# A change to a kernel

A Trainium2 kernel in raw Bass. Each change is traced through the code before it is run; then its result is given, and at the end why.

## The inputs

From the reference program:

~~~python
kernel_name = 'mk_gnn_resnorm_d4_gnn_r32_4dd994'
~~~

The reference program's inputs, by name, type and shape:

~~~text
x: float32 [3125, 64]
src: int32 [103125]
dst: int32 [103125]
edge_attr_3: float32 [103125, 3]
edge_attr_64: float32 [103125, 64]
L0_gnn_W: float32 [64, 128]
L0_gnn_attn_l: float32 [2, 64]
L0_gnn_attn_r: float32 [2, 64]
L0_gnn_bn_gamma: float32 [64]
L0_gnn_bn_beta: float32 [64]
L1_gnn_W_fc: float32 [256, 64]
L1_gnn_mu: float32 [4, 3]
L1_gnn_inv_sigma: float32 [4, 3]
L1_gnn_bias: float32 [64]
L3_gnn_W: float32 [64, 64]
L3_gnn_att_src: float32 [64]
L3_gnn_att_dst: float32 [64]
L3_gnn_bias: float32 [64]
~~~

## The kernel

This version passes the check below. Parts that the changes do not touch are left out, as marked.

~~~python
from contextlib import ExitStack
import concourse.bass as bass
from concourse import mybir
F32 = mybir.dt.float32
I32 = mybir.dt.int32
I16 = mybir.dt.int16
BF16 = mybir.dt.bfloat16
ALU = mybir.AluOpType
ACT = mybir.ActivationFunctionType
AX = mybir.AxisListType.X
N = 3125
E = 103125
D = 64
P = 128
J = 810
EP = P * J
NP = 125
NK = N // NP
G = 18
U = 5
NG = J // G
IT = NG // U
BIG = 1e37
EPS = 1e-5
SLOPE = 0.2
ROWW = [132, 256, 64, 66]
UNITS = [2, 4, 1, 1]
CORRW = [132, 64, 64, 66]
CH = [65, 64, 64, 65]
CHUNKS = [(0, 6), (6, 13), (13, 19), (19, 25)]
C = [0, 2, 4, 4]
GP = [G - c for c in C]
AHEAD = [0, 1, 1, 2]
LOTS = 5
LB = NK // LOTS
DVE_LOTS = [0, 3, 4, 4]
DRING = 5
class Step:
    def __init__(self, eng, sem):
        self.eng, self.sem, self.total, self.local, self.it, self.per = eng, sem, 0, 0, None, 0
    def link(self, ins):
        ins.then_inc(self.sem, 1)
        self.local += 1
        if self.it is None:
            self.total, self.local = self.total + 1, 0
            self.eng.wait_ge(self.sem, self.total)
        else:
            self.eng.wait_ge(self.sem, self.it * self.per + (self.total + self.local))
    def enter(self, it, per):
        self.it, self.per, self.local = it, per, 0
    def leave(self, iterations):
        assert self.local == self.per, (self.local, self.per)
        self.total += iterations * self.per
        self.it, self.local = None, 0
def gnn(nc, x, src, src_t, dst, attr3, attr64, w0, attn_l, attn_r, gamma, beta,
        w1, mu, inv_sigma, bias1, w3, att_src, att_dst, bias3, out):
    with ExitStack() as ctx:
        def sb(name, shape, dt=F32):
            return ctx.enter_context(nc.sbuf_tensor(name, shape, dt))
        def dram(name, shape, dt=F32):
            return nc.dram_tensor(name, shape, dt, kind="Internal").ap()
        def sem(name):
            return ctx.enter_context(nc.semaphore(name))
# ... lines 64 to 70 left out
        ring = ring_big[:, 0:U * G * 65].rearrange("p (s j f) -> p s j f", s=U, j=G)
# ... lines 72 to 74 left out
        wz = sb("wz", [P, 4, 65 * (G + 1)])
# ... lines 76 to 81 left out
        dec = dec_run[:, 0:2, :]
# ... lines 83 to 85 left out
        RROW = 2 * G * 132
# ... lines 87 to 89 left out
        def hot(l, i):
            n = LB * C[l] * P // 2
            if l == 1:
                space, o = (before_loops, i * n) if i < 3 else (rows_big, 2 * G * 256 + (i - 3) * n)
            else:
                space, o = rows_big, 2400 + i * n
            return space[0:NP, o:o + n].bitcast(BF16).rearrange("p (b e) -> p b e", b=LB)
        ends = rows_big[0:NP, 0:NK * 256]
        er_mx = sb("er_mx", [P, 2 * J + 2 * (J + 1)])
# ... lines 99 to 103 left out
        keep = sb("keep", [P, J])
        gauss = sb("gauss", [P, 4, J])
        dot = sb("dot", [P, 2, G])
        def spare(l):
            return er_mx[0:NP, :] if l == 1 else gauss[0:NP, :, :].rearrange("p k j -> p (k j)")
        def split(l):
            return spare(l)[:, 0:NK * 96].bitcast(BF16).rearrange("p (k t f) -> p k t f", k=NK, t=3)
        def srow16(l, slot):
            n = C[l] * 65
            o = slot % U % 3 * n
            return xw[:, :, :].rearrange("p k f -> p (k f)")[:, o:o + n].bitcast(I16).rearrange("p (c e) -> p c e", c=C[l])[:, :, 0:P]
        def srow32(l):
            if l == 1:
                return spare(1)[:, NK * 96:NK * 96 + C[1] * P].bitcast(I32)
            return er[0:NP, 1, 0:C[l] * P].bitcast(I32)
        logit = sb("logit", [P, 2, G])
        wexp_in = sb("wexp_in", [P, U, 2, 2, G])
        wexp = sb("wexp", [P, U, 2, 2, G])
        idx = sb("idx", [P, U, G], I32)
        dst_i = sb("dst_i", [P, J + 1], I32)
# ... lines 124 to 163 left out
        att3 = sb("att3", [D, 2])
        vecs = sb("vecs", [P, 6, D])
        feat_b = sb("feat_b", [NP, 4, D])
        mu_b = sb("mu_b", [P, 12])
        inv_b = sb("inv_b", [P, 12])
        mi_b = sb("mi_b", [P, 12])
        carry_t = sb("carry_t", [P, 4, P + 1])
        mc = sb("mc", [P, 2, P + 1])
        cexp_in = sb("cexp_in", [P, 2, 2, P])
        cexp = sb("cexp", [P, 2, 2, P])
        tail_s = sb("tail_s", [P, 2, P])
        carry = sb("carry", [P, 256])
        st = sb("st", [NP, 12, NK])
        bn = sb("bn", [NP, 3, D])
        parts = prod_tail[0:NP, :].rearrange("p (c f) -> p c f", f=D)
        eps = sb("eps", [P, 1])
        zero = sb("zero", [P, 1])
        nexp_in = sb("nexp_in", [NP, 3, 2, NK])
        nexp = sb("nexp", [NP, 3, 2, NK])
        loop_logit = sb("loop_logit", [NP, NK])
        pt = [ctx.enter_context(nc.psum_tensor(f"pt{i}", [P, 512], F32)) for i in range(2)]
        pa = [ctx.enter_context(nc.psum_tensor(f"pa{i}", [P, 512], F32)) for i in range(4)]
        pb = [ctx.enter_context(nc.psum_tensor(f"pb{i}", [P, 512], F32)) for i in range(2)]
        dve_step = sem("dve_step")
        preset, dst_loaded, w_loaded, x_loaded, attr3_loaded = (sem(n) for n in (
            "preset", "dst_loaded", "w_loaded", "x_loaded", "attr3_loaded"))
        iota_done, total_ready, ident_ready = sem("iota_done"), sem("total_ready"), sem("ident_ready")
        dstf_ready, dst_stored, cross_ready = sem("dstf_ready"), sem("dst_stored"), sem("cross_ready")
        drow = [sem(f"drow{i}") for i in range(DRING)]
        drow_used, starts_ready, starts_stored, next_loaded, put_ready = (sem(n) for n in (
            "drow_used", "starts_ready", "starts_stored", "next_loaded", "put_ready"))
        zero_ready, zeroed, diag_ready, rows_bcast = (sem(n) for n in (
            "zero_ready", "zeroed", "diag_ready", "rows_bcast"))
        wt_psum, wt_copied, att_ready, vec_psum, vec_ready = (sem(n) for n in (
            "wt_psum", "wt_copied", "att_ready", "vec_psum", "vec_ready"))
        gauss_in, gauss_sq, gauss_sum, gauss_ready = (sem(n) for n in (
            "gauss_in", "gauss_sq", "gauss_sum", "gauss_ready"))
        ern_ready, ern_stored, er_first_in, er_put, er_loaded = (sem(n) for n in (
            "ern_ready", "ern_stored", "er_first_in", "er_put", "er_loaded"))
        x_ready, x_stored, sel_ready, negc_psum = (sem(n) for n in (
            "x_ready", "x_stored", "sel_ready", "negc_psum"))
# ... lines 205 to 209 left out
        w_ready = {l: sem(f"w_ready{l}") for l in (0, 3)}
        dec_ready = [sem(f"dec_ready{l}") for l in range(4)]
        scanned = [sem(f"scanned{l}") for l in range(4)]
        rows_copied = [sem(f"rows_copied{l}") for l in range(4)]
        row_free = [[sem(f"row_free{l}_{r}") for r in range(2)] for l in range(4)]
        tail_ready, tails_t, exp_in, exp_ready, carry_scanned, carry_back, carry_ready = (sem(n) for n in (
            "tail_ready", "tails_t", "exp_in", "exp_ready", "carry_scanned", "carry_back", "carry_ready"))
        corr_psum, corr_copied = sem("corr_psum"), sem("corr_copied")
        ends_in = [sem(f"ends_in{c}") for c in range(len(CHUNKS))]
        proj_read = sem("proj_read")
        agg_ready, agg_t, agg_tc, proj_done, stat_ready, stat_sum, sqrt_in, sqrt_out = (sem(n) for n in (
            "agg_ready", "agg_t", "agg_tc", "proj_done", "stat_ready", "stat_sum", "sqrt_in", "sqrt_out"))
        out_stored = sem("out_stored")
        split_ready = {l: sem(f"split_ready{l}") for l in (1, 2, 3)}
        srow_loaded = {l: sem(f"srow_loaded{l}") for l in (1, 2, 3)}
        srow_ready = {l: sem(f"srow_ready{l}") for l in (1, 2, 3)}
        hot_ready = {l: sem(f"hot_ready{l}") for l in (1, 2, 3)}
        hot_diff = {l: sem(f"hot_diff{l}") for l in (1, 2, 3)}
        hot_made = {l: sem(f"hot_made{l}") for l in (1, 2, 3)}
        hot_used = {l: sem(f"hot_used{l}") for l in (1, 2, 3)}
        filled = {l: sem(f"filled{l}") for l in (1, 2, 3)}
        assert NG == U * IT and J == G * NG
        def wz3(k, ch=65):
            return wz[:, k, :].rearrange("p (f j) -> p f j", f=65)[:, 0:ch, :]
        def dec3(k, ch=65):
            return dec[:, k, :].rearrange("p (f j) -> p f j", f=65)[:, 0:ch, :]
        def run3(k, ch=65):
            return run[:, k, :].rearrange("p (f j) -> p f j", f=65)[:, 0:ch, :]
        def row_slot(l, r):
            w = ROWW[l]
            return rows_big[:, r * G * w:(r + 1) * G * w].rearrange("p (j c) -> p j c", c=w)
        def run_store(l, g):
            return run_tab[l][0:EP, :].rearrange("(p j) c -> p j c", j=J)[:, bass.ds(g * G, G), :]
        def bank_blocks(l):
            per = 512 // CORRW[l]
            return [(b, min(b + per, NK)) for b in range(0, NK, per)]
        def chunk_of(k):
            return next(c for c, (b0, b1) in enumerate(CHUNKS) if b0 <= k < b1)
        ROUNDS = [sum(len(bank_blocks(m)) for m in range(l)) for l in range(5)]
        NPROJ = [1, 2, 0, 1]
        PROJ_READS = [0, len(CHUNKS), 2 * len(CHUNKS), 2 * len(CHUNKS)]
        SOFT = (0, 3)
        BATCHES, BATCH0 = [], []
        for l in range(4):
# ... lines 254 to 261 left out
        COPIES = [2, 1, 1, 2]
        CREDIT = [4, 2, 1, 2]
        ROW_USES = [(0, 3), (0, 2), (1, 3), (1, 2), (2, 3)]
        def fetch_bank(c):
            return (pa + pb)[c]
        def rows_in(l):
            return 16 * (IT * sum(GP[:l]) + GP[l])
        def agg_of(l):
            if l == 1:
                return ends[:, :].rearrange("p (k c) -> p k c", k=NK)
            w = 128 if l == 0 else 64
            return wz[0:NP, :, :].rearrange("p a c -> p (a c)")[:, 0:NK * w].rearrange("p (k c) -> p k c", k=NK)
        block = ctx.enter_context(nc.Block())
        @block.sync
        def _(sp):
            def load_indices(l, g, s):
                sp.wait_ge(slot_free[l], g + 1)
                sp.dma_start(idx[:, s, :], src.rearrange("(p j) -> p j", j=J)[:, bass.ds(g * G, G)]
                             ).then_inc(idx_loaded[s], 16)
                if l == 0:
                    sp.dma_start(bond[:, s, :],
                                 attr64.rearrange("(p j) f -> p (j f)", j=J)[:, bass.ds(g * (G * D), G * D)]
                                 ).then_inc(bond_loaded[s], 16)
            dst2 = dst.rearrange("(p j) -> p j", j=J)
# ... lines 286 to 318 left out
            def store_er():
                sp.dma_start(er_tab.rearrange("(p k) h -> p k h", k=NK), er_n[:, :, :]).then_inc(ern_stored, 16)
            def load_er(n):
                sp.wait_ge(er_put, 16 * NK * n)
                sp.dma_start(er_raw, er_edges[0:EP, :].rearrange("(p j) h -> p j h", j=J)).then_inc(er_loaded, 16)
# ... lines 324 to 361 left out
        def _(pool):
# ... lines 363 to 369 left out
            def fetch_dst_rows():
                pool.wait_ge(dst_stored, 16)
                pool.wait_ge(cross_ready, 1)
                for k in range(NK):
                    if k >= DRING:
                        pool.wait_ge(drow_used, k - DRING + 1)
                    nc.gpsimd.indirect_dma_start(
                        drows[:, k % DRING, :], None, dst_rows,
                        bass.IndirectOffsetOnAxis(ap=bound_i[:, k:k + 1], axis=0)).then_inc(drow[k % DRING], 16)
            def gather_group(l, loads, s):
                pool.wait_ge(idx_loaded[s], loads + 16 * IT * l)
                nc.gpsimd.nop(nofuse=True)
                for j in range(GP[l]):
                    nc.gpsimd.indirect_dma_start(
                        ring[:, s, j, 0:D], None, x_tab[l],
                        bass.IndirectOffsetOnAxis(ap=idx[:, s, j:j + 1], axis=0)).then_inc(gathered[s], 16)
            def scatter_er(n):
                pool.wait_ge(ern_stored, 16 * n)
                if n == 1:
                    pool.wait_ge(put_ready, 1)
                    pool.wait_ge(zeroed, 80)
                for k in range(NK):
                    nc.gpsimd.indirect_dma_start(
                        er_edges, bass.IndirectOffsetOnAxis(ap=put_i[:, k:k + 1], axis=0),
                        er_n[:, k, :], None).then_inc(er_put, 16)
                nc.gpsimd.indirect_dma_start(
                    er_first[:, :], None, er_tab,
                    bass.IndirectOffsetOnAxis(ap=dst_i[:, 1:2], axis=0)).then_inc(er_first_in, 16)
            for l in range(4):
                if l > 0:
                    pool.wait_ge(x_stored, 16 * l)
                if l in SOFT:
                    gather_group(l, 16, 0)
                    if l == 0:
# ... lines 404 to 406 left out
                    for s in range(2 if l == 0 else 1, U):
                        gather_group(l, 16, s)
                with nc.gpsimd.Fori(1 if l in SOFT else 0, IT) as it:
                    for s in range(U):
                        gather_group(l, it * 16 + 16, s)
                pool.wait_ge(row_free[l][0], 16 * (3 * IT + 1))
                pool.wait_ge(row_free[l][1], 16 * (2 * IT + 1))
                for k in range(NK):
                    nc.gpsimd.indirect_dma_start(
                        ends[:, k * ROWW[l]:(k + 1) * ROWW[l]], None, run_tab[l],
                        bass.IndirectOffsetOnAxis(ap=end_i[:, k:k + 1], axis=0)).then_inc(ends_in[chunk_of(k)], 16)
        @block.scalar
        def _(act):
            act.wait_ge(w_loaded, 16 * 15)
            nc.scalar.mul(wst0h[:, :], wst0[:, :], 0.5).then_inc(wt_copied, 1)
            act.wait_ge(wt_psum, 1)
            nc.scalar.copy(w0t[:, :], pb[0][:, 0:D]).then_inc(wt_copied, 1)
            nc.scalar.copy(w3t[:, :], pb[0][0:D, D:2 * D]).then_inc(wt_copied, 1)
            nc.scalar.copy(wst1[:, :, :], pb[0][:, 2 * D:4 * D].rearrange("p (a o) -> p a o", a=2)
                           ).then_inc(wt_copied, 1)
            nc.scalar.copy(w1t[:, :, :], pb[0][0:D, 4 * D:8 * D].rearrange("p (k o) -> p k o", k=4)).then_inc(wt_copied, 1)
            act.wait_ge(vec_psum, 1)
            nc.scalar.copy(vecs[:, :, :], pb[1][:, 0:6 * D].rearrange("p (v f) -> p v f", v=6)).then_inc(vec_ready, 1)
            act.wait_ge(gauss_in, 1)
            act.wait_ge(attr3_loaded, 16)
            for k in range(4):
                if k >= 2:
                    act.wait_ge(gauss_sum, k - 1)
                for d in range(3):
                    nc.scalar.activation(squares[:, k % 2, d, :], pseudo[:, :, d], ACT.Square,
                                         bias=mi_b[:, 3 * k + d:3 * k + d + 1],
                                         scale=inv_b[:, 3 * k + d:3 * k + d + 1]).then_inc(gauss_sq, 1)
            act.wait_ge(gauss_sum, 4)
            nc.scalar.activation(gauss[:, :, :], gauss[:, :, :], ACT.Exp, scale=-0.5).then_inc(gauss_ready, 1)
            def decays(l, g, s):
                act.wait_ge(scanned[l], g * UNITS[l] + 1)
                if l in SOFT:
                    for h in range(UNITS[l]):
                        nc.scalar.copy(dec3(h)[:, :, 1:G + 1],
                                       wexp[:, s, 1, h:h + 1, :].broadcast_to([P, 65, G])).then_inc(dec_ready[l], 1)
                else:
                    flag = keep if l == 1 else neg
                    nc.scalar.copy(dec3(s % 2, D)[:, :, 1:G + 1],
                                   flag[:, bass.ds(g * G, G)].rearrange("p (a j) -> p a j", a=1)
                                   .broadcast_to([P, D, G])).then_inc(dec_ready[l], 1)
            def store_rows(l, g, it, s):
                before, per = ROW_USES[s]
                units, ch, stride = UNITS[l], CH[l], ROWW[l] // UNITS[l]
                slot = row_slot(l, s % 2)
                act.wait_ge(row_free[l][s % 2], it * (16 * per) + 16 * (before + 1))
                for k in range(units):
                    act.wait_ge(scanned[l], g * units + (k + 2))
                    nc.scalar.copy(slot[:, :, k * stride:k * stride + ch],
                                   run3(k % 2, ch)[:, :, 1:G + 1].rearrange("p f j -> p j f")
                                   ).then_inc(rows_copied[l], 1)
                    if l in SOFT:
                        nc.scalar.copy(slot[:, :, k * stride + 65:k * stride + 66],
                                       mxv[:, k, bass.ds(g * G + 1, G)].rearrange("p (j a) -> p j a", a=1)
                                       ).then_inc(rows_copied[l], 1)
                act.wait_ge(rows_copied[l], g * (units * COPIES[l]) + (units * COPIES[l] + CREDIT[l]))
                act.dma_start(run_store(l, g), slot).then_inc(row_free[l][s % 2], 16)
            def load_srow(l, n):
                act.dma_start(srow32(l), src_t[bass.ds(n * G + GP[l], C[l]), :].rearrange("c e -> (c e)")
                              .partition_broadcast(NP)).then_inc(srow_loaded[l], 16)
            def convert_srow(l, n, slot):
                act.wait_ge(srow_loaded[l], n * 16 + 16)
                act.wait_ge(hot_ready[l], n * DVE_LOTS[l] + DVE_LOTS[l])
                nc.scalar.copy(srow16(l, slot), srow32(l).rearrange("p (c e) -> p c e", c=C[l])
                               ).then_inc(srow_ready[l], 1)
                act.wait_ge(srow_ready[l], n + 1)
                if not isinstance(n, int) or n + 1 < NG:
                    load_srow(l, n + 1)
            def hot_lots(l, n, slot):
                for i in range(DVE_LOTS[l], LOTS):
                    act.wait_ge(hot_used[l], n * LOTS + (i + 1))
                    for b in range(LB):
                        k = i * LB + b
                        nc.scalar.activation(hot(l, i)[:, b, :].rearrange("p (c e) -> p c e", c=C[l]),
                                             srow16(l, slot), ACT.Abs, bias=nid[:, k:k + 1],
                                             scale=-1.0).then_inc(hot_diff[l], 1)
                    done = (LOTS - DVE_LOTS[l]) * LB
                    act.wait_ge(hot_diff[l], n * done + (i - DVE_LOTS[l] + 1) * LB)
                    nc.scalar.activation(hot(l, i), hot(l, i), ACT.Relu, bias=ones[0:NP, 0:1],
                                         scale=-1.0).then_inc(hot_made[l], 1)
            rounds = exps = roots = batch = 0
            def node_exp(t, shape_in):
                act.wait_ge(exp_in, exps + 1)
                nc.scalar.activation(t, shape_in, ACT.Exp).then_inc(exp_ready, 1)
            def node_sqrt(t, sums=None, scale=1.0 / D, bias=eps):
                act.wait_ge(sqrt_in, roots + 1)
                nc.scalar.activation(t, t if sums is None else sums, ACT.Sqrt, scale=scale,
                                     bias=bias[0:NP, :]).then_inc(sqrt_out, 1)
            for l in range(4):
                units = UNITS[l]
                nc.scalar.sem_inc(row_free[l][0], 16)
                nc.scalar.sem_inc(row_free[l][1], 16)
                nc.scalar.sem_inc(rows_copied[l], CREDIT[l])
                ahead = AHEAD[l]
                if ahead:
                    nc.scalar.sem_inc(hot_ready[l], 2 * DVE_LOTS[l])
                    load_srow(l, 0)
                    act.wait_ge(split_ready[l], 1)
                    for n in range(ahead + 1):
                        convert_srow(l, n, n)
                        hot_lots(l, n, n)
                def act_group(it, s):
                    g = it * U + s
                    more = ahead and (not isinstance(g, int) or g + ahead + 1 < NG)
                    if more:
                        convert_srow(l, g + (ahead + 1), s + ahead + 1)
                    if l in SOFT:
                        act.wait_ge(logits_ready[l], g + 1)
                        nc.scalar.activation(wexp[:, s, :, 0:units, :], wexp_in[:, s, :, 0:units, :],
                                             ACT.Exp).then_inc(w_ready[l], 1)
                        act.wait_ge(w_ready[l], g + 1)
                    if l in SOFT:
                        decays(l, g, s)
                    if l == 2:
                        act.wait_ge(gathered[s], it * (16 * GP[l]) + rows_in(l))
                        act.wait_ge(filled[2], g + 2)
                        nc.scalar.copy(wz3(s % 2, D)[:, :, 1:G + 1],
                                       ring[:, s, :, 0:D].rearrange("p j f -> p f j")).then_inc(slot_free[2], 1)
                    store_rows(l, g, it, s)
                    if l not in SOFT and (not isinstance(g, int) or g + 1 < NG):
                        decays(l, g + 1, (s + 1) % U)
                    if more:
                        hot_lots(l, g + (ahead + 1), s + ahead + 1)
                if l not in SOFT:
                    decays(l, 0, 0)
                with nc.scalar.Fori(0, IT - 1) as it:
                    for s in range(U):
                        act_group(it, s)
                for s in range(U):
                    act_group(IT - 1, s)
                if l in SOFT:
                    node_exp(cexp[:, :, 0:units, :], cexp_in[:, :, 0:units, :])
                    exps += 1
                act.wait_ge(carry_back, l + 1)
                width = CORRW[l]
                nc.scalar.copy(carry[:, 0:width], pb[1][:, 0:width]).then_inc(carry_ready, 1)
                for b0, b1 in bank_blocks(l):
                    act.wait_ge(corr_psum, rounds + 1)
                    nc.scalar.copy(corr[:, b0 * width:b1 * width],
                                   pa[rounds % 4][0:NP, 0:(b1 - b0) * width]).then_inc(corr_copied, 1)
                    rounds += 1
                width = 64 if l == 3 else 128
                for b0, b1 in CHUNKS:
                    if l in SOFT:
                        parts = 2 if l == 0 else 3
                        node_exp(nexp[:, 0:parts, 0:units, b0:b1], nexp_in[:, 0:parts, 0:units, b0:b1])
                        exps += 1
                    for lot in BATCHES[l][chunk_of(b0)][0]:
                        act.wait_ge(agg_t, batch + 1)
                        if batch >= 2:
                            act.wait_ge(proj_done, batch - 1)
                        nc.scalar.copy(proj_t[0:width, batch % 2, 0:len(lot) * NP],
                                       pt[batch % 2][0:width, 0:len(lot) * NP]).then_inc(agg_tc, 1)
                        batch += 1
                    if l in (1, 3) and b0:
# ... lines 566 to 574 left out
                if l == 0:
                    node_sqrt(norm[:, :], scale=1.0, bias=zero)
                    roots += 1
                    act.wait_ge(stat_sum, 2)
                    node_sqrt(bn[:, 2, :], pb[0][0:NP, 0:D], 1.0 / N)
                    roots += 1
                    node_sqrt(st[:, 1, :])
                    roots += 1
        @block.tensor
        def _(pe):
            pe.wait_ge(diag_ready, 1)
            nc.tensor.matmul(pa[0][:, 0:256], ones[:, :], diag[:, 0:2, :].rearrange("p a b -> p (a b)"),
                             start=True, stop=True).then_inc(rows_bcast, 1)
            pe.wait_ge(w_loaded, 16 * 15)
            nc.tensor.transpose(pb[0][:, 0:D], w03[:, 0:128], ident[0:D, 0:D])
            nc.tensor.transpose(pb[0][0:D, D:2 * D], w03[:, 128:192], ident[0:D, 0:D])
            for a in range(2):
                last = nc.tensor.transpose(pb[0][:, (2 + a) * D:(3 + a) * D], w1a[:, a * 128:(a + 1) * 128],
                                           ident[0:D, 0:D])
            for k in range(4):
                last = nc.tensor.transpose(pb[0][0:D, (4 + k) * D:(5 + k) * D], w1a[:, k * D:(k + 1) * D], ident[0:D, 0:D])
            last.then_inc(wt_psum, 1)
            pe.wait_ge(wt_copied, 5)
            pe.wait_ge(att_ready, 1)
            for v in range(4):
                nc.tensor.matmul(pb[1][:, v * D:(v + 1) * D], attb[:, v, :], w0t[:, :], start=True, stop=True)
            for v in range(4, 6):
                last = nc.tensor.matmul(pb[1][:, v * D:(v + 1) * D], attb[0:D, v, :], w3t[:, :], start=True, stop=True)
            last.then_inc(vec_psum, 1)
            pe.wait_ge(sel_ready, 1)
            for b in range(NK):
                last = nc.tensor.matmul(pt[1][0:NP, b:b + 1], sel[:, b::NK], ones[:, 0:1], start=True, stop=True)
            last.then_inc(negc_psum, 1)
            rounds = 0
            for l in range(4):
                units, ch, w = UNITS[l], CH[l], CORRW[l]
                stride = ROWW[l] // units
                if AHEAD[l]:
# ... lines 613 to 669 left out
                def arrived(c):
                    if l == 1:
                        b0, b1 = CHUNKS[c]
                        pe.wait_ge(ends_in[c], 16 * 2 * (b1 - b0))
                    else:
                        pe.wait_ge(agg_ready, (0 if l == 0 else len(CHUNKS)) + c + 1)
                def turn(n, lot):
                    if n >= 2:
                        pe.wait_ge(agg_tc, n - 1)
                    for i, (b, c) in enumerate(lot):
                        last = nc.tensor.transpose(pt[n % 2][0:width, i * NP:(i + 1) * NP],
                                                   agg[:, b, c * 128:c * 128 + width], ident[0:NP, 0:NP])
                    last.then_inc(agg_t, 1)
# ... lines 683 to 707 left out
        def _(dve):
# ... lines 709 to 730 left out
            CONT, SINGLE, NEXT, PASS, STOP, TAKE = range(6)
            def fl(i):
                return flags[:, i:i + 1]
# ... lines 734 to 748 left out
            link(v.tensor_copy(last_row[:, :], pa[0][:, 0:P]))
            less = wz[0:NP, :, :].rearrange("p a c -> p (a c)")[:, 0:NK * P].rearrange("p (k b) -> p k b", k=NK)
            dve.wait_ge(iota_done, 3)
            link(v.tensor_tensor(less, last_row[0:NP, :].rearrange("p (a b) -> p a b", a=1).broadcast_to([NP, NK, P]),
                                 nid[:, :].rearrange("p (k a) -> p k a", a=1).broadcast_to([NP, NK, P]), ALU.is_lt))
            link(v.tensor_reduce(cross[:, :], less, AX, ALU.add))
            link(v.tensor_scalar(cross[:, :], cross[:, :], float(P - 1), None, ALU.min))
# ... lines 756 to 768 left out
            def node_dot(dst_ap, vec):
                link(v.tensor_tensor(xt[:, :, :], xs[:, :, :], vec.rearrange("p (a f) -> p a f", a=1)
                                     .broadcast_to([NP, NK, D]), ALU.mult))
                link(v.tensor_reduce(dst_ap, xt[:, :, :], AX, ALU.add))
            dve.wait_ge(vec_ready, 1)
            dve.wait_ge(x_loaded, 16)
            node_dot(er_n[:, :, 0], vecs[0:NP, 2, :])
            node_dot(er_n[:, :, 1], vecs[0:NP, 3, :])
            v.sem_inc(ern_ready, 1)
            for k in range(NK):
# ... lines 779 to 791 left out
            link(v.tensor_scalar(has[:, :], deg, 1.0, None, ALU.min))
            link(v.tensor_scalar(nege[:, :], has[:, :], -1.0, BIG, ALU.add, ALU.mult))
            link(v.tensor_tensor(t1, t1, has[:, :], ALU.mult))
            link(v.tensor_scalar(t1, t1, float(EP), None, ALU.add))
# ... lines 796 to 802 left out
            for k in range(4):
                dve.wait_ge(gauss_sq, 3 * (k + 1))
                link(v.tensor_tensor(gauss[:, k, :], squares[:, k % 2, 0, :], squares[:, k % 2, 1, :], ALU.add))
                link(v.tensor_tensor(gauss[:, k, :], gauss[:, k, :], squares[:, k % 2, 2, :], ALU.add))
                v.sem_inc(gauss_sum, 1)
            def expand_er(n, heads):
                dve.wait_ge(er_loaded, 16 * n)
                dve.wait_ge(er_first_in, 16 * n)
                for h in range(heads):
                    last_scan = v.tensor_tensor_scan(er[:, h, :], keep[:, :], er_raw[:, :, h], er_first[:, h:h + 1],
                                                     ALU.mult, ALU.add)
                link(last_scan)
                link(v.memset(mxv[:, :, 0:1], -BIG))
            def split_features(l, t):
                link(v.tensor_copy(split(l)[:, :, 0, :], t))
                link(v.tensor_tensor(xw[:, :, :], t, split(l)[:, :, 0, :], ALU.subtract))
                link(v.tensor_copy(split(l)[:, :, 1, :], xw[:, :, :]))
                link(v.tensor_tensor(xw[:, :, :], xw[:, :, :], split(l)[:, :, 1, :], ALU.subtract))
                link(v.tensor_copy(split(l)[:, :, 2, :], xw[:, :, :]))
                v.sem_inc(split_ready[l], 1)
                v.sem_inc(hot_used[l], LOTS)
                v.sem_inc(filled[l], 1)
            def make_hot(l, g, slot):
                if isinstance(g, int) and g >= NG:
                    return
                dve.wait_ge(srow_ready[l], g + 1)
                for i in range(DVE_LOTS[l]):
                    dve.wait_ge(hot_used[l], g * LOTS + (i + 1))
                    for b in range(LB):
                        k = i * LB + b
                        last_hot = v.tensor_scalar(hot(l, i)[:, b, :].rearrange("p (c e) -> p c e", c=C[l]),
                                                   srow16(l, slot), nid[:, k:k + 1], None, ALU.is_equal)
                    last_hot.then_inc(hot_ready[l], 1)
            def fill(l, g, slot):
                if isinstance(g, int) and g >= NG:
                    return
                slot = slot % U
                dve.wait_ge(hot_used[l], g * LOTS + 2 * LOTS)
                dve.wait_ge(slot_free[l], g + 1)
                for c in range(C[l]):
                    ins = v.tensor_reduce(ring[:, slot, GP[l] + c, 0:D],
                                          fetch_bank(c)[:, 0:3 * D].rearrange("p (t f) -> p f t", t=3),
                                          AX, ALU.add)
                ins.then_inc(filled[l], 1)
            def prepare(l):
                op_max = l == 2
                for k in range(4):
                    v.memset(wz3(k)[:, :, 0:1], -BIG if op_max else 0.0)
                for k in range(2):
                    ins = v.memset(dec3(k)[:, :, 0:1], -BIG if op_max else 0.0)
                link(ins)
                v.sem_inc(scanned[l], 1)
            def logits(l, g, it, s):
                heads = UNITS[l]
                vec0 = 0 if l == 0 else 4
                dve.wait_ge(gathered[s], it * (16 * GP[l]) + rows_in(l))
                if l == 3:
                    dve.wait_ge(filled[l], g + 2)
                if l == 0:
                    dve.wait_ge(bond_loaded[s], it * 16 + 16)
                    link(v.tensor_tensor(ring[:, s, :, 0:D], ring[:, s, :, 0:D],
                                         bond[:, s, :].rearrange("p (j f) -> p j f", j=G), ALU.add))
                for h in range(heads):
                    ins = v.tensor_tensor(prod[:, h, :, :], ring[:, s, :, 0:D],
                                          vecs[:, vec0 + h:vec0 + h + 1, :].broadcast_to([P, G, D]), ALU.mult)
                link(ins)
                link(v.tensor_reduce(dot[:, 0:heads, :], prod[:, 0:heads, :, :], AX, ALU.add))
                link(v.tensor_tensor(dot[:, 0:heads, :], dot[:, 0:heads, :], er[:, 0:heads, bass.ds(g * G, G)], ALU.add))
                link(v.scalar_tensor_tensor(logit[:, 0:heads, :], dot[:, 0:heads, :], SLOPE, dot[:, 0:heads, :],
                                            ALU.mult, ALU.max))
                for h in range(heads):
                    ins = v.tensor_tensor_scan(mxv[:, h, bass.ds(g * G + 1, G)], neg[:, bass.ds(g * G, G)],
                                               logit[:, h, :], mxv[:, h, bass.ds(g * G, 1)], ALU.add, ALU.max)
                link(ins)
                now, before = mxv[:, 0:heads, bass.ds(g * G + 1, G)], mxv[:, 0:heads, bass.ds(g * G, G)]
                link(v.tensor_tensor(wexp_in[:, s, 1, 0:heads, :], before,
                                     neg[:, bass.ds(g * G, G)].rearrange("p (a j) -> p a j", a=1)
                                     .broadcast_to([P, heads, G]), ALU.add))
                v.tensor_tensor(wexp_in[:, s, 0, 0:heads, :], logit[:, 0:heads, :], now, ALU.subtract)
                v.tensor_tensor(wexp_in[:, s, 1, 0:heads, :], wexp_in[:, s, 1, 0:heads, :], now,
                                ALU.subtract).then_inc(logits_ready[l], 1)
            def scans(l, g, s):
                units, ch = UNITS[l], CH[l]
                if l in SOFT:
                    dve.wait_ge(w_ready[l], g + 1)
                if l != 2:
                    for k in range(units):
                        weight = wexp[:, s, 0, k:k + 1, :] if l in SOFT else gauss[:, k:k + 1, bass.ds(g * G, G)]
                        ins = v.tensor_tensor(wz3(k, ch)[:, :, 1:G + 1], ring[:, s, :, 0:ch].rearrange("p j f -> p f j"),
                                              weight.broadcast_to([P, ch, G]), ALU.mult)
                    link(ins)
                    v.sem_inc(slot_free[l], 1)
                else:
                    dve.wait_ge(slot_free[2], g + (U + 1))
                def keep_last(k):
                    to = wz3((s + 1) % U % 2 if l == 2 else k, ch)
                    dve.wait_ge(scanned[l], g * units + (k + 2))
                    return v.tensor_copy(to[:, :, 0:1], run3(k % 2, ch)[:, :, G:G + 1])
                for k in range(units):
                    if l in SOFT or k == 0:
                        dve.wait_ge(dec_ready[l], g * (units if l in SOFT else 1) + ((k if l in SOFT else 0) + 1))
                    dve.wait_ge(rows_copied[l], g * (units * COPIES[l]) + (k * COPIES[l] + 1))
                    d = dec[:, k if l in SOFT else s % 2, 0:ch * (G + 1)]
                    z = wz[:, s % 2 if l == 2 else k, 0:ch * (G + 1)]
                    ops = (ALU.add, ALU.max) if l == 2 else (ALU.mult, ALU.add)
                    v.tensor_tensor_scan(run[:, k % 2, 0:ch * (G + 1)], d, z, 0.0, *ops).then_inc(scanned[l], 1)
                    if 0 < k < units - 1:
                        link(keep_last(k - 1))
                    elif k > 0:
                        keep_last(k - 1)
                link(keep_last(units - 1))
            def loop_soft(l):
                a, f = (7, 2) if l == 0 else (6, 2)
                def group(it, s):
                    g = it * U + s
                    nxt = it + 1 if s == U - 1 else it
                    if l == 3:
                        fill(l, g + 1, s + 1)
                        make_hot(l, g + 2, s + 2)
                    if not isinstance(g, int) or g + 1 < NG:
                        logits(l, g + 1, nxt, (s + 1) % U)
                    scans(l, g, s)
                if l == 3:
                    make_hot(l, 0, 0)
                    fill(l, 0, 0)
                    make_hot(l, 1, 1)
                    expand_er(2, 1)
                logits(l, 0, 0, 0)
                with nc.vector.Fori(0, IT - 1) as it:
                    step.enter(it, U * (a + f))
                    for s in range(U):
                        group(it, s)
                step.leave(IT - 1)
                for s in range(U):
                    group(IT - 1, s)
            def loop_plain(l):
                def group(it, s):
                    g = it * U + s
                    fill(l, g, s)
                    make_hot(l, g + 1, s + 1)
                    if l == 1:
                        dve.wait_ge(gathered[s], it * (16 * GP[l]) + rows_in(l))
                        dve.wait_ge(filled[1], g + 2)
                    scans(l, g, s)
                make_hot(l, 0, 0)
                with nc.vector.Fori(0, IT - 1) as it:
                    step.enter(it, U * (1 if l == 2 else 4))
                    for s in range(U):
                        group(it, s)
                step.leave(IT - 1)
                for s in range(U):
                    group(IT - 1, s)
            n_exp = n_root = 0
            def carries(l):
                nonlocal n_exp
                units, ch = UNITS[l], CH[l]
                if l in SOFT:
                    for h in range(units):
                        ins = v.tensor_scalar(diag[:, h, :], ident[:, :], mxv[:, h, J:J + 1], None, ALU.mult)
                    link(ins)
                v.sem_inc(tail_ready, 1)
                dve.wait_ge(tails_t, l + 1)
                tails = pb[0]
                if l in SOFT:
                    mrow = pt[0][:, 0:units * P].rearrange("p (h b) -> p h b", h=units)
                    for h in range(units):
                        ins = v.tensor_tensor_scan(mc[:, h, 1:P + 1], negpass_b[:, :], mrow[:, h, :], -BIG,
                                                   ALU.add, ALU.max)
                    link(ins)
                    v.tensor_tensor(cexp_in[:, 1, 0:units, :], mrow, mc[:, 0:units, 1:P + 1], ALU.subtract)
                    link(v.tensor_tensor(cexp_in[:, 0, 0:units, :], mc[:, 0:units, 0:P],
                                         negpass_b[:, :].rearrange("p (a b) -> p a b", a=1)
                                         .broadcast_to([P, units, P]), ALU.add))
                    v.tensor_tensor(cexp_in[:, 0, 0:units, :], cexp_in[:, 0, 0:units, :], mc[:, 0:units, 1:P + 1],
                                    ALU.subtract).then_inc(exp_in, 1)
                    n_exp += 1
                    dve.wait_ge(exp_ready, n_exp)
                    for h in range(units):
                        ins = v.tensor_tensor(tail_s[0:ch, h, :], tails[0:ch, h * P:(h + 1) * P], cexp[0:ch, 1, h, :],
                                              ALU.mult)
                    link(ins)
                    for h in range(units):
                        ins = v.tensor_tensor_scan(carry_t[0:ch, h, 1:P + 1], cexp[0:ch, 0, h, :], tail_s[0:ch, h, :],
                                                   0.0, ALU.mult, ALU.add)
                else:
                    for k in range(units):
                        ins = v.tensor_tensor_scan(
                            carry_t[0:ch, k, 1:P + 1], (negpass_b if l == 2 else pass_b)[0:ch, :],
                            tails[0:ch, k * P:(k + 1) * P], -BIG if l == 2 else 0.0,
                            *((ALU.add, ALU.max) if l == 2 else (ALU.mult, ALU.add)))
                ins.then_inc(carry_scanned, 1)
            def bk(ap, n):
                return ap.rearrange("p (k a) -> p k a", a=1).broadcast_to([NP, ap.shape[1], n])
            def bf(ap, n=NK):
                return ap.rearrange("p (a f) -> p a f", a=1).broadcast_to([NP, n, D])
            def merge_soft(l, b0, b1):
                nonlocal n_exp
                heads, nk = UNITS[l], b1 - b0
                e4 = ends[:, b0 * ROWW[l]:b1 * ROWW[l]].rearrange("p (k h c) -> p k h c", k=nk, h=heads)
                c4 = corr[:, b0 * ROWW[l]:b1 * ROWW[l]].rearrange("p (k h c) -> p k h c", k=nk, h=heads)
# ... lines 1003 to 1010 left out
                def both(ap):
                    return ap[:, b0:b1].rearrange("p (a k) -> p a k", a=1).broadcast_to([NP, heads, nk])
                s0, s1 = x0[:, 0:heads, :], x1[:, 0:heads, :]
                m_all, den = m_all[:, 0:heads, :], den[:, 0:heads, :]
# ... lines 1015 to 1038 left out
                for h in range(heads):
                    to = agg[:, :, h * D:(h + 1) * D]
                    v.tensor_tensor(to, e4[:, :, h, 0:D], bk(f0[:, h, :], D), ALU.mult)
                    link(v.tensor_tensor(c4[:, :, h, 0:D], c4[:, :, h, 0:D], bk(f1[:, h, :], D), ALU.mult))
                    ins = v.tensor_tensor(to, to, c4[:, :, h, 0:D], ALU.add)
                    if l == 3:
                        link(ins)
                        link(v.tensor_tensor(xt[:, b0:b1, :], xs[:, b0:b1, :], bk(f2[:, h, :], D), ALU.mult))
                        ins = v.tensor_tensor(to, to, xt[:, b0:b1, :], ALU.add)
                link(ins)
                v.sem_inc(agg_ready, 1)
            def root(t):
                nonlocal n_root
                v.sem_inc(sqrt_in, 1)
                n_root += 1
                dve.wait_ge(sqrt_out, n_root)
                link(v.reciprocal(t, t))
            def free_slots(l):
                if l == 3:
                    link(v.memset(ring[:, :, :, D:D + 1], 1.0))
                v.sem_inc(slot_free[l], U)
            def projected(l, b0, b1):
                dve.wait_ge(proj_done, BATCHES[l][chunk_of(b0)][1])
                p = pa[chunk_of(b0)][0:NP, 0:(b1 - b0) * D].rearrange("p (k f) -> p k f", f=D)
                w = xw[:, b0:b1, :]
                if l == 0:
                    ins = v.tensor_copy(w, p)
                else:
                    ins = v.tensor_tensor(w, w, p, ALU.add)
                link(ins)
                v.sem_inc(proj_read, 1)
# ... lines 1070 to 1089 left out
            def part_sum(c):
                b0, b1 = CHUNKS[c]
                projected(0, b0, b1)
                link(v.tensor_reduce(parts[:, c, :], xw[:, b0:b1, :].rearrange(by_f), AX, ALU.add))
                v.sem_inc(stat_ready, 1)
# ... lines 1095 to 1171 left out
_INS = ["x", "src", "src_t", "dst", "edge_attr_3", "edge_attr_64", "L0_gnn_W", "L0_gnn_attn_l", "L0_gnn_attn_r",
        "L0_gnn_bn_gamma", "L0_gnn_bn_beta", "L1_gnn_W_fc", "L1_gnn_mu", "L1_gnn_inv_sigma", "L1_gnn_bias",
        "L3_gnn_W", "L3_gnn_att_src", "L3_gnn_att_dst", "L3_gnn_bias"]
def kernel(**inputs):
# ... lines 1176 to 1180 left out
    for name in _INS:
# ... lines 1182 to 1189 left out
        args.append(nc.dram_tensor(f"in_{name}", a.shape, mybir.dt.from_np(a.dtype), kind="ExternalInput").ap())
    args.append(nc.dram_tensor("out_0", (N, D), F32, kind="ExternalOutput").ap())
# ... lines 1192 to 1194 left out
~~~

## The check

Each version is built for the chip and then run in the instruction-level simulator with its race detector on. The run must end, and the outputs must be finite and agree with the reference within bounds. A version can fail by a data race, a semaphore race, a deadlock, NaN or inf, wrong values, a read of memory that it has not written, or a refusal by the build. The simulator fills memory that was never written with NaN and refuses most reads of bytes that still belong to an earlier tile. The race detector takes semaphore waits and drains, with what follows from them, as order. Queue order serves between TensorE's matmuls and transposes, except in the row-tile case below; on another engine it does not order a compute instruction's write after an earlier compute instruction's read, whatever the distance. It also counts as data races, when nothing orders them, two engines on one PSUM bank and 32-partition quadrant, reads included; two matmuls from different row tiles of one tiling mode into one bank and quadrant; and two Pool instructions in which different Q7 cores both read or both write the same 16 partitions, the cores being counted from each operand's start partition. A wait on an engine's compute instruction covers its earlier compute instructions. Most reads of SBUF or PSUM bytes last written under another tensor's name are refused, padding included.

## Change 1, to the kernel above

~~~diff
--- before.py
+++ after.py
@@ -181,9 +181,11 @@
         nexp_in = sb("nexp_in", [NP, 3, 2, NK])
         nexp = sb("nexp", [NP, 3, 2, NK])
         loop_logit = sb("loop_logit", [NP, NK])
-        pt = [ctx.enter_context(nc.psum_tensor(f"pt{i}", [P, 512], F32)) for i in range(2)]
-        pa = [ctx.enter_context(nc.psum_tensor(f"pa{i}", [P, 512], F32)) for i in range(4)]
-        pb = [ctx.enter_context(nc.psum_tensor(f"pb{i}", [P, 512], F32)) for i in range(2)]
+        ps = ctx.enter_context(nc.psum_tensor("ps", [P, 8 * 512], F32))
+        pt, pa, pb = ([ps[:, i * 512:(i + 1) * 512] for i in of] for of in ((0, 1), (2, 3, 4, 5), (6, 7)))
+        wz_p = ps[:, 2 * 512:2 * 512 + 2 * 65 * (G + 1)].rearrange("p (k c) -> p k c", k=2)
+        vecs_p = pb[1][:, 0:6 * D].rearrange("p (v f) -> p v f", v=6)
+        wnow_p = pb[1][:, 6 * D:6 * D + 2 * G].rearrange("p (h j) -> p h j", h=2)
         dve_step = sem("dve_step")
         preset, dst_loaded, w_loaded, x_loaded, attr3_loaded = (sem(n) for n in (
             "preset", "dst_loaded", "w_loaded", "x_loaded", "attr3_loaded"))
@@ -229,8 +231,12 @@
         hot_used = {l: sem(f"hot_used{l}") for l in (1, 2, 3)}
         filled = {l: sem(f"filled{l}") for l in (1, 2, 3)}
         assert NG == U * IT and J == G * NG
-        def wz3(k, ch=65):
-            return wz[:, k, :].rearrange("p (f j) -> p f j", f=65)[:, 0:ch, :]
+        def wz3(k, ch=65, of=wz):
+            return of[:, k, :].rearrange("p (f j) -> p f j", f=65)[:, 0:ch, :]
+        def wz_of(l):
+            return wz_p if l == 0 else wz
+        def vecs_of(l):
+            return vecs_p if l == 0 else vecs
         def dec3(k, ch=65):
             return dec[:, k, :].rearrange("p (f j) -> p f j", f=65)[:, 0:ch, :]
         def run3(k, ch=65):
@@ -846,8 +852,8 @@
                 ins.then_inc(filled[l], 1)
             def prepare(l):
                 op_max = l == 2
-                for k in range(4):
-                    v.memset(wz3(k)[:, :, 0:1], -BIG if op_max else 0.0)
+                for k in range(UNITS[l] if l == 0 else 4):
+                    v.memset(wz3(k, of=wz_of(l))[:, :, 0:1], -BIG if op_max else 0.0)
                 for k in range(2):
                     ins = v.memset(dec3(k)[:, :, 0:1], -BIG if op_max else 0.0)
                 link(ins)
@@ -864,7 +870,7 @@
                                          bond[:, s, :].rearrange("p (j f) -> p j f", j=G), ALU.add))
                 for h in range(heads):
                     ins = v.tensor_tensor(prod[:, h, :, :], ring[:, s, :, 0:D],
-                                          vecs[:, vec0 + h:vec0 + h + 1, :].broadcast_to([P, G, D]), ALU.mult)
+                                          vecs_of(l)[:, vec0 + h:vec0 + h + 1, :].broadcast_to([P, G, D]), ALU.mult)
                 link(ins)
                 link(v.tensor_reduce(dot[:, 0:heads, :], prod[:, 0:heads, :, :], AX, ALU.add))
                 link(v.tensor_tensor(dot[:, 0:heads, :], dot[:, 0:heads, :], er[:, 0:heads, bass.ds(g * G, G)], ALU.add))
@@ -885,17 +891,19 @@
                 units, ch = UNITS[l], CH[l]
                 if l in SOFT:
                     dve.wait_ge(w_ready[l], g + 1)
+                if l == 0:
+                    link(v.tensor_copy(wnow_p, wexp[:, s, 0, :, :]))
                 if l != 2:
                     for k in range(units):
-                        weight = wexp[:, s, 0, k:k + 1, :] if l in SOFT else gauss[:, k:k + 1, bass.ds(g * G, G)]
-                        ins = v.tensor_tensor(wz3(k, ch)[:, :, 1:G + 1], ring[:, s, :, 0:ch].rearrange("p j f -> p f j"),
+                        weight = wnow_p[:, k:k + 1, :] if l == 0 else wexp[:, s, 0, k:k + 1, :] if l == 3 else gauss[:, k:k + 1, bass.ds(g * G, G)]
+                        ins = v.tensor_tensor(wz3(k, ch, wz_of(l))[:, :, 1:G + 1], ring[:, s, :, 0:ch].rearrange("p j f -> p f j"),
                                               weight.broadcast_to([P, ch, G]), ALU.mult)
                     link(ins)
                     v.sem_inc(slot_free[l], 1)
                 else:
                     dve.wait_ge(slot_free[2], g + (U + 1))
                 def keep_last(k):
-                    to = wz3((s + 1) % U % 2 if l == 2 else k, ch)
+                    to = wz3((s + 1) % U % 2 if l == 2 else k, ch, wz_of(l))
                     dve.wait_ge(scanned[l], g * units + (k + 2))
                     return v.tensor_copy(to[:, :, 0:1], run3(k % 2, ch)[:, :, G:G + 1])
                 for k in range(units):
@@ -903,7 +911,7 @@
                         dve.wait_ge(dec_ready[l], g * (units if l in SOFT else 1) + ((k if l in SOFT else 0) + 1))
                     dve.wait_ge(rows_copied[l], g * (units * COPIES[l]) + (k * COPIES[l] + 1))
                     d = dec[:, k if l in SOFT else s % 2, 0:ch * (G + 1)]
-                    z = wz[:, s % 2 if l == 2 else k, 0:ch * (G + 1)]
+                    z = wz_of(l)[:, s % 2 if l == 2 else k, 0:ch * (G + 1)]
                     ops = (ALU.add, ALU.max) if l == 2 else (ALU.mult, ALU.add)
                     v.tensor_tensor_scan(run[:, k % 2, 0:ch * (G + 1)], d, z, 0.0, *ops).then_inc(scanned[l], 1)
                     if 0 < k < units - 1:
@@ -912,7 +920,7 @@
                         keep_last(k - 1)
                 link(keep_last(units - 1))
             def loop_soft(l):
-                a, f = (7, 2) if l == 0 else (6, 2)
+                a, f = (7, 3) if l == 0 else (6, 2)
                 def group(it, s):
                     g = it * U + s
                     nxt = it + 1 if s == U - 1 else it
@@ -956,6 +964,9 @@
             def carries(l):
                 nonlocal n_exp
                 units, ch = UNITS[l], CH[l]
+                if l == 0:
+                    for k in range(units):
+                        v.tensor_copy(wz3(k)[:, :, 0:1], wz3(k, of=wz_p)[:, :, 0:1])
                 if l in SOFT:
                     for h in range(units):
                         ins = v.tensor_scalar(diag[:, h, :], ident[:, :], mxv[:, h, J:J + 1], None, ALU.mult)
~~~

### Trace

1. Hunks in order.
- Hunk 1: eight one-bank PSUM tensors become one tensor `ps` [128, 4096] F32. `pt`, `pa` and `pb` are slices of banks 0-1, 2-5 and 6-7. New views are `wz_p`, `vecs_p` and `wnow_p`.
- Hunk 2: `wz3` gains `of`; `wz_of(l)` and `vecs_of(l)` pick the PSUM views for l == 0.
- Hunk 3: `prepare(0)` memsets column 0 of two units of `wz_p`; other layers keep four units of `wz`.
- Hunk 4: the `prod` multiply in `logits` reads `vecs_p` in layer 0.
- Hunk 5: `scans(0)` gains a linked copy `wexp` -> `wnow_p`; the multiply reads `wnow_p` and writes `wz_p`; `keep_last` writes `wz_p`.
- Hunk 6: the scan's `z` comes from `wz_of(l)`.
- Hunk 7: `f` goes from 2 to 3 in layer 0.
- Hunk 8: `carries(0)` copies column 0 of both units from `wz_p` to `wz`.

2. PSUM extents. `ps` holds 4096 x 4 = 16384 bytes per partition, the whole 16 KiB. The old eight tensors already took all of it, so no unseen PSUM tensor can exist beside them. `wz_p` runs from column 1024 over 2*65*19 = 2470 columns to 3494, which covers banks 2 to 5 and bank 6 up to its column 422. `pb[1]` starts at 3584, so there is no overlap. `vecs_p` is columns 0-383 of bank 7 and `wnow_p` is 384-419, disjoint. The indices match: `pa` = banks 2-5, `pb` = 6, 7. `fetch_bank(c)` concatenates two lists, and they are still lists.

3. Shapes. `wz_p[:, k, :]` has 1235 = 65*19 elements and splits into f=65, j=19, as `wz` does after its own slice. `z` takes `0:65*19`, full. `wexp[:, s, 0, :, :]` is [P, 2, 18] and `wnow_p` is [P, 2, 18]. `wnow_p[:, k:k+1, :]` broadcasts to [P, 65, 18] as the old weight did. `vecs_p[:, h:h+1, :]` with vec0 = 0 is [P, 1, 64]. All agree.

4. Legality of PSUM operands. The Trainium skill's PSUM page allows a VectorE instruction at most one tensor input from PSUM, the second being read as zeros. The inputs are:
- `prod`: `ring` (SBUF) and `vecs_p`, one.
- weighting: `ring` and `wnow_p`, one, with a PSUM output.
- scan: `dec` (SBUF) and `z` (PSUM), one, with SBUF output `run`.
- `keep_last`: SBUF source.
- carries copy: one PSUM source.

Every write into PSUM is F32, a 4-byte dtype. Unit 0 spans columns 1024-2258, so a DVE operand crosses banks; the one-bank limit is stated for a matmul, and the same skill's errata page lets one instruction read several banks. On writes across banks its text is less direct, though its measured PSUM accesses with a one-row step put a second block in the next bank for VectorE. No refusal follows.

5. Who writes `vecs_p` before its first read? PE runs six matmuls into `pb[1][:, v * D:(v + 1) * D]`, v = 0..5, and `last.then_inc(vec_psum, 1)`. ACT waits for that, reads the bank into `vecs`, and increments `vec_ready`. DVE has `dve.wait_ge(vec_ready, 1)` before `node_dot`, hence before any `logits(0, ...)`. Both PE's writes and ACT's read are therefore behind DVE's first access to bank 7. The values are the ones copied to `vecs`.

6. Can `prepare(0)` memset banks 2-6 while PE or ACT still uses them? Early users are the `rows_bcast` matmul in `pa[0]`, the weight transposes in `pb[0]` and ACT's four copies from `pb[0]`. The call is in a part left out. Yet `def prepare` stands after `dve.wait_ge(vec_ready, 1)` in the same traced function, so the call cannot precede that wait. `vec_ready` comes from ACT's copy after the `pb[0]` copies, and PE's `vec_psum` follows the transposes and `pa[0]`. DVE's own read of `pa[0]` into `last_row` is linked. What remains for PE is the `negc` group into `pt[1]`, bank 1, outside `wz_p`. Ordered.

7. Other engines in banks 2-7 during the layer 0 loop. ACT's `act_group` for l = 0 does the `Exp` on `wexp`, `decays` into `dec`, and `store_rows` from `run` and `mxv`; all are SBUF. ACT's next PSUM read, `pb[1][:, 0:width]`, waits on `carry_back`. PE's layer 0 code is partly left out. The printed branch `if AHEAD[l]` is false for l = 0, so no hot fetch runs there, and the DVE side hands over by `v.sem_inc(tail_ready, 1)`. GpSimd has no PSUM operand. No printed line collides.

8. Link counts. `logits(0)` links: bond add, `prod`, reduce, `er` add, leaky, max scan, `wexp_in` = 7. `scans(0)` links: the new copy, the weighting, the final `keep_last(1)` = 3. With units = 2 the test `0 < k < units - 1` is never true. A group has 10 links and five groups have 50 = U * (7 + 3). The assert in `leave` holds. At it = 0 the waits run total+1 to total+50; a middle trip it = 4 has base 200; IT = 9, so the loop makes 8 trips and adds 400, and the last five groups link outside it. The values meet.

9. Reuse of `wnow_p`. Group g copies after `w_ready[0] >= g + 1` and waits through `link`. Both multiplies read it, and `link(ins)` waits on the second, which covers the first. Group g+1's copy comes after that wait, so write after read is ordered. The bank 7 reads of `vecs_p` by `prod` are on the same engine, with disjoint columns. `wexp[:, s]` is rewritten by ACT five groups later behind `logits_ready[0]`, incremented after this group's linked copy.

10. Reuse of `wz_p`. In group g the multiplies write columns 1-18 and are linked before the scans. The scans read the unit and increment `scanned`. `keep_last(0)` waits for `g*2 + 2`: `prepare` gave 1 and g*2 scans came earlier, so the value means scan 0 of this group is complete. `keep_last(1)` waits for `g*2 + 3`, scan 1. For g = 0 these are 2 and 3; for g = 44, 90 and 91. Then column 0 is overwritten, and the link on `keep_last(1)` covers `keep_last(0)`. The next group's scan sees the right seed. Every element the scan reads was written: column 0 by `prepare` at first, 1-18 by the multiply.

11. Does dropping the `wz` memset in layer 0 leave a read uncovered? Layer 0's DVE multiply and scan no longer touch `wz`. The tail transposes need the last column 0 values; the PE lines are left out. `carries(0)` writes `wz3(k)[:, :, 0:1]` for k = 0, 1 over all 65 channels. Its source was linked at the last group. The two copies carry no link, but `link(ins)` on the `diag` operation comes after them and covers them, and only then does `tail_ready` rise. One earlier use of `wz`, `less`, is linked. Layers 1 to 3 still memset all four units.

12. After the handover PE writes `tails` into bank 6 and later `pb[1]` and `pa`. DVE's last `wz_p` read is the carries copy, before `tail_ready`; its last `vecs_p` and `wnow_p` reads are linked too. Layer 3 reads `vecs` and `wexp` in SBUF, so overwritten bank 7 is harmless. Merging eight names into one removes no order and gives no stale-name read.

13. Weighing. No printed line gives a fault. The riskiest new access is `prepare(0)` and the weighting writing bank 6, which PE and ACT used as `pb[0]`; `dve.wait_ge(vec_ready, 1)` closes its start, and `link(ins)` before `v.sem_inc(tail_ready, 1)` closes its end. The remaining doubt lies in unseen PE lines of layer 0. The forecast is that the version passes.

Verdict before the run: it passes the check (chance of passing: 87 in 100).

### Result

The version passed the check. It also gave the right result on a Trainium2 chip.

## Why change 1 passed

A near version failed with a data race:

~~~text
PsumBankConflict: PSUM bank conflict (core 0): DVE READ(ps) and the earlier Activation READ(ps) both use PSUM bank 0, partitions 0-31, and nothing orders them: the earlier instruction is Activation instruction #22 and engine DVE is only synchronized with Activation instructions through #20.
Prior Instruction I-2503 : ACT TensorCopy out=[dt.float32@ps_set+2260:[[4096, 128], [19, 65], [1, 18]]] in=[dt.float32@ps_set+54:[[4096, 128], [0, 65], [1, 18]]]  update:S[dec_ready0]++1
[cut]
~~~

From that version to this one (the hunks that bear on the fault; 5 others are left out):

~~~diff
--- before.py
+++ after.py
@@ -184,7 +184,7 @@
         ps = ctx.enter_context(nc.psum_tensor("ps", [P, 8 * 512], F32))
         pt, pa, pb = ([ps[:, i * 512:(i + 1) * 512] for i in of] for of in ((0, 1), (2, 3, 4, 5), (6, 7)))
-        wexp_p = ps[:, 0:U * 4 * G].rearrange("p (s e h j) -> p s e h j", s=U, e=2, h=2)
-        dec_p = ps[:, 2 * 512:2 * 512 + 2 * 65 * (G + 1)].rearrange("p (k c) -> p k c", k=2)
+        wz_p = ps[:, 2 * 512:2 * 512 + 2 * 65 * (G + 1)].rearrange("p (k c) -> p k c", k=2)
         vecs_p = pb[1][:, 0:6 * D].rearrange("p (v f) -> p v f", v=6)
+        wnow_p = pb[1][:, 6 * D:6 * D + 2 * G].rearrange("p (h j) -> p h j", h=2)
         dve_step = sem("dve_step")
         preset, dst_loaded, w_loaded, x_loaded, attr3_loaded = (sem(n) for n in (
@@ -232,14 +232,12 @@
         filled = {l: sem(f"filled{l}") for l in (1, 2, 3)}
         assert NG == U * IT and J == G * NG
-        def wz3(k, ch=65):
-            return wz[:, k, :].rearrange("p (f j) -> p f j", f=65)[:, 0:ch, :]
-        def dec_of(l):
-            return dec_p if l == 0 else dec
-        def wexp_of(l):
-            return wexp_p if l == 0 else wexp
+        def wz3(k, ch=65, of=wz):
+            return of[:, k, :].rearrange("p (f j) -> p f j", f=65)[:, 0:ch, :]
+        def wz_of(l):
+            return wz_p if l == 0 else wz
         def vecs_of(l):
             return vecs_p if l == 0 else vecs
-        def dec3(l, k, ch=65):
-            return dec_of(l)[:, k, :].rearrange("p (f j) -> p f j", f=65)[:, 0:ch, :]
+        def dec3(k, ch=65):
+            return dec[:, k, :].rearrange("p (f j) -> p f j", f=65)[:, 0:ch, :]
         def run3(k, ch=65):
             return run[:, k, :].rearrange("p (f j) -> p f j", f=65)[:, 0:ch, :]
@@ -451,9 +449,9 @@
                 if l in SOFT:
                     for h in range(UNITS[l]):
-                        nc.scalar.copy(dec3(l, h)[:, :, 1:G + 1],
-                                       wexp_of(l)[:, s, 1, h:h + 1, :].broadcast_to([P, 65, G])).then_inc(dec_ready[l], 1)
+                        nc.scalar.copy(dec3(h)[:, :, 1:G + 1],
+                                       wexp[:, s, 1, h:h + 1, :].broadcast_to([P, 65, G])).then_inc(dec_ready[l], 1)
                 else:
                     flag = keep if l == 1 else neg
-                    nc.scalar.copy(dec3(l, s % 2, D)[:, :, 1:G + 1],
+                    nc.scalar.copy(dec3(s % 2, D)[:, :, 1:G + 1],
                                    flag[:, bass.ds(g * G, G)].rearrange("p (a j) -> p a j", a=1)
                                    .broadcast_to([P, D, G])).then_inc(dec_ready[l], 1)
@@ -525,5 +523,5 @@
                     if l in SOFT:
                         act.wait_ge(logits_ready[l], g + 1)
-                        nc.scalar.activation(wexp_of(l)[:, s, :, 0:units, :], wexp_in[:, s, :, 0:units, :],
+                        nc.scalar.activation(wexp[:, s, :, 0:units, :], wexp_in[:, s, :, 0:units, :],
                                              ACT.Exp).then_inc(w_ready[l], 1)
                         act.wait_ge(w_ready[l], g + 1)
@@ -894,8 +892,10 @@
                 if l in SOFT:
                     dve.wait_ge(w_ready[l], g + 1)
+                if l == 0:
+                    link(v.tensor_copy(wnow_p, wexp[:, s, 0, :, :]))
                 if l != 2:
                     for k in range(units):
-                        weight = wexp_of(l)[:, s, 0, k:k + 1, :] if l in SOFT else gauss[:, k:k + 1, bass.ds(g * G, G)]
-                        ins = v.tensor_tensor(wz3(k, ch)[:, :, 1:G + 1], ring[:, s, :, 0:ch].rearrange("p j f -> p f j"),
+                        weight = wnow_p[:, k:k + 1, :] if l == 0 else wexp[:, s, 0, k:k + 1, :] if l == 3 else gauss[:, k:k + 1, bass.ds(g * G, G)]
+                        ins = v.tensor_tensor(wz3(k, ch, wz_of(l))[:, :, 1:G + 1], ring[:, s, :, 0:ch].rearrange("p j f -> p f j"),
                                               weight.broadcast_to([P, ch, G]), ALU.mult)
                     link(ins)
~~~

It could most easily have broken in the layer 0 loop, where ScalarE works between VectorE's steps. There ScalarE's `Exp` writes `wexp`, and the copies in `decays` read `wexp` and write `dec3(h)`, all in SBUF. So no printed ScalarE line in the loop touches PSUM. VectorE alone makes the PSUM copy, `link(v.tensor_copy(wnow_p, wexp[:, s, 0, :, :]))`, in bank 7, and alone uses `wz_p` in banks 2 to 6.

The near version kept `wexp_p` in bank 0. The message's input offset 54 is 3*18, i.e. s=0, e=1, h=1. Its output 2260 is 1024+1235+1, unit 1 of `dec_p`. That is the second copy in `decays`. VectorE's read is likely the weighting multiply on `wexp_of(l)[:, s, 0, k:k + 1, :]`, behind `w_ready` only, which covers the `Exp` but not the later copies. `dec_ready` is awaited only afterwards, before the scan.

The deciding rule, from the message and the skill's PSUM page, is that two engines on one bank and quadrant need an order, even when both only read. At the start, `dve.wait_ge(vec_ready, 1)` covers the earlier PE and ScalarE use of banks 2, 6 and 7. At the end, linked work precedes `v.sem_inc(tail_ready, 1)`.

The trace in hindsight. The forecast was right. Step 7 decided it: in the layer 0 loop ScalarE's `Exp`, `decays` and `store_rows` stay off PSUM, so VectorE has banks 2 to 7 to itself. The recount agrees: 2470 columns, end at 3494, 10 links per group, 50 per trip, 400 over 8 trips, waits 90 and 91 at g = 44. Steps 6, 7, 11 and 12 rested partly on left-out lines: the call of `prepare`, TensorE's layer 0 part and the tail transposes. The pass settles these for the simulator. Step 4's doubt about VectorE writes across banks is settled by the correct chip run for these shapes.

To carry over. When a buffer moves from SBUF to PSUM, list every engine that reads or writes its bank and quadrant, and check that a wait orders each pair of different engines, reads against reads included. A private copy made and used by one engine removes the pair if its source stays in SBUF and no other engine uses the copy's bank and quadrant meanwhile.
